# A change to a kernel

A Trainium2 kernel in raw Bass. Each change is traced through the code before it is run; then its result is given, and at the end why.

## The inputs

From the reference program:

~~~python
kernel_name = 'mk_xattn_ffn_d1_seqx_r8_b2b9db'
~~~

The reference program's inputs, by name, type and shape:

~~~text
x: float32 [8, 128, 512]
ctx_4096: float32 [8, 128, 512]
mask_BxSxS2_ff0: float32 [8, 128, 128]
L0_xattn_wq: float32 [512, 4096]
L0_xattn_wk: float32 [512, 1024]
L0_xattn_wv: float32 [512, 1024]
L0_xattn_wo: float32 [4096, 512]
L0_ffn_gate_w: int32 [512, 1792]
L0_ffn_gate_z: int32 [4, 1792]
L0_ffn_gate_s: float32 [4, 1792]
L0_ffn_up_w: int32 [512, 1792]
L0_ffn_up_z: int32 [4, 1792]
L0_ffn_up_s: float32 [4, 1792]
L0_ffn_down_w: int32 [1792, 512]
L0_ffn_down_z: int32 [14, 512]
L0_ffn_down_s: float32 [14, 512]
~~~

## The kernel

This version passes the check below. Parts that the changes do not touch are left out, as marked.

~~~python
from contextlib import ExitStack
import numpy as np
import concourse.bass as bass
from concourse import mybir
F32 = mybir.dt.float32
F32R = mybir.dt.float32r
I32 = mybir.dt.int32
ALU = mybir.AluOpType
ACT = mybir.ActivationFunctionType
RMAX = bass.bass_isa.ReduceOp.max
P = 128
B = 8
SEQ = 128
DM = 512
KT = DM // P
DK = 128
GROUPS = 8
HPG = 4
HB = B // 2
TOK = HB * SEQ
TILES = GROUPS * B
FF = 1792
FT = FF // (2 * P)
NW = 6
EPS = 1e-5
ROPE_BASE = 10000.0
SCALE = float(DK) ** -0.5
CHUNKS = 6
POS_K, POS_V = 0, 5
# ... lines 30 to 35 stand in the diff
    e.wait_ge(sem, value)
def build(nc, x, ctx, mask, wq, wk, wv, wo, gate_w, gate_z, gate_s, up_w, up_z, up_s,
          down_w, down_z, down_s, cos_in, sin_in, out):
    with ExitStack() as top:
        def sb(stack, name, shape, dt=F32):
            return stack.enter_context(nc.sbuf_tensor(name, shape, dt))
        def sem(name):
            return top.enter_context(nc.semaphore(name))
        acc = sb(top, "acc", [P, B, DM])
        xT_hi = sb(top, "xT_hi", [P, KT, B * SEQ], F32R)
        xT_lo = sb(top, "xT_lo", [P, KT, B * SEQ], F32R)
        Qf = sb(top, "Qf", [P, 2, HB, HPG, SEQ])
        stage = Qf[:, 1].rearrange("p b h q -> p b (h q)")
        cosT = sb(top, "cosT", [P, SEQ])
        sinT = sb(top, "sinT", [P, SEQ])
        ident = sb(top, "ident", [P, P])
        ones = sb(top, "ones", [P, P], F32R)
        ones_f = sb(top, "ones_f", [P, P])
# ... lines 54 to 60 stand in the diff
            cT_hi = sb(a, "cT_hi", [P, KT, B * SEQ], F32R)
            cT_lo = sb(a, "cT_lo", [P, KT, B * SEQ], F32R)
            W_hi = sb(a, "W_hi", [P, CHUNKS, KT, DK], F32R)
# ... lines 64 to 80 stand in the diff
            P_lo = sb(a, "P_lo", [P, 2, HPG * SEQ], F32R)
            seed = sb(a, "seed", [P, HPG * SEQ])
            nrec = sb(a, "nrec", [P, HPG * SEQ])
            O_hi = sb(a, "O_hi", [P, HPG * SEQ], F32R)
            O_lo = sb(a, "O_lo", [P, HPG * SEQ], F32R)
        mask_raw = (seed, nrec)
        with ExitStack() as f:
            F_w = sb(f, "F_w", [P, NW, DM])
            F_z = sb(f, "F_z", [P, NW, DM], I32)
            F_s = sb(f, "F_s", [P, NW, DM])
            G_hi = sb(f, "G_hi", [P, NW, DM], F32R)
            G_lo = sb(f, "G_lo", [P, NW, DM], F32R)
            sg = sb(f, "sg", [P, TOK])
            hf = sb(f, "hf", [P, TOK])
            h_hi = sb(f, "h_hi", [P, 2, B * SEQ], F32R)
# ... lines 96 to 109 stand in the diff
        s_wo_raw, s_wo_hi, s_wo_lo = sem("s_wo_raw"), sem("s_wo_hi"), sem("s_wo_lo")
        s_proj, s_rot, s_roped = sem("s_proj"), sem("s_rot"), sem("s_roped")
        s_rope_cos, s_rope_sin = sem("s_rope_cos"), sem("s_rope_sin")
        s_khi, s_klo = sem("s_khi"), sem("s_klo")
        s_vcopy, s_vt, s_vhi, s_vlo = sem("s_vcopy"), sem("s_vt"), sem("s_vhi"), sem("s_vlo")
        s_qhi, s_qlo, s_qlo_first = sem("s_qhi"), sem("s_qlo"), sem("s_qlo_first")
        s_scores, s_masked, s_max_go = sem("s_scores"), sem("s_masked"), sem("s_max_go")
        s_max, s_shift = sem("s_max"), sem("s_shift")
        s_exp, s_phi, s_plo = sem("s_exp"), sem("s_phi"), sem("s_plo")
        s_sum, s_pv, s_ln, s_seed = sem("s_sum"), sem("s_pv"), sem("s_ln"), sem("s_seed")
        s_newton, s_on, s_ohi, s_olo = sem("s_newton"), sem("s_on"), sem("s_ohi"), sem("s_olo")
        s_op, s_acc = sem("s_op"), sem("s_acc")
        s_fin = [sem(f"s_fin{m}") for m in range(NW)]
        s_fsub, s_fmul, s_fhi, s_flo = sem("s_fsub"), sem("s_fmul"), sem("s_fhi"), sem("s_flo")
        s_gu, s_silu, s_h, s_hhi, s_hlo = sem("s_gu"), sem("s_silu"), sem("s_h"), sem("s_hhi"), sem("s_hlo")
        s_down, s_facc, s_out = sem("s_down"), sem("s_facc"), sem("s_out")
# ... lines 126 to 141 stand in the diff
        wk_v = wk.rearrange("(t p) n -> p t n", p=P)
        wv_v = wv.rearrange("(t p) n -> p t n", p=P)
        wo_v = wo.rearrange("(h p) n -> p h n", p=DK)
# ... lines 145 to 148 left out
        def by_batch(ap):
            return ap.rearrange("p (b q) -> p b q", b=HB)
# ... lines 151 to 157 left out
        def _(sp):
            def load_piece(group, pos):
                wait_pos(sp, s_wlo, CHUNKS * group + pos - 1)
                if pos == POS_K:
                    src = wk_v[:, :, bass.ds(group * DK, DK)]
                elif pos == POS_V:
                    src = wv_v[:, :, bass.ds(group * DK, DK)]
                else:
                    src = wq_v[:, :, bass.ds((group * HPG + HEAD_OF[pos]) * DK, DK)]
                sp.dma_start(W_raw[:, pos % 2], src).then_inc(s_raw[pos % 2], 16)
            def load_wo(group):
                wait_pos(sp, s_wo_lo, HPG * group)
# ... lines 170 to 185 stand in the diff
                what, b = JOBS[n]
                if what == "c":
                    sp.wait_ge(s_job, staged_before(n) + 1)
                    sp.dma_start(stage_of(n), ctx[b]).then_inc(s_c[b - HB], 16)
# ... lines 190 to 193 left out
            def load_ffn(t, m):
                if m < 4:
                    w_v, z, s = (gate_v, gate_z, gate_s) if m % 2 == 0 else (up_v, up_z, up_s)
                    col = t * (2 * P) + (m // 2) * P
                    sp.dma_start(F_w[:, m, :].bitcast(I32).rearrange("p (t n) -> p t n", t=KT),
                                 w_v[:, :, bass.ds(col, P)]).then_inc(s_fin[m], 16)
                    for dst, src in ((F_z, z), (F_s, s)):
                        sp.dma_start(dst[:, m, :].rearrange("p (t n) -> p t n", t=KT),
                                     src[:, bass.ds(col, P)].partition_broadcast(P)).then_inc(s_fin[m], 16)
# ... lines 203 to 221 left out
        def _(pool):
# ... lines 223 to 236 left out
            def tile(g, k, last=False):
# ... lines 238 to 243 left out
                nc.gpsimd.tensor_tensor(sc[:, k % 2, :], sc[:, k % 2, :], smax[:, :],
                                        ALU.subtract).then_inc(s_shift, 1)
# ... lines 246 to 257 left out
                    tile(g, k)
            for k in range(B):
                tile(GROUPS - 1, k, last=True)
# ... lines 261 to 268 stand in the diff
                for m in (0, 1):
                    scale_piece(t + 1, m)
            for m in (2, 3, 4, 5):
                scale_piece(FT - 1, m)
        @block.scalar
# ... lines 274 to 280 stand in the diff
                else:
                    dst = cT_hi if what == "c" else xT_hi
                    nc.scalar.copy(dst[:, :, b * SEQ:(b + 1) * SEQ], by_batch(bank)).then_inc(s_job_hi, 1)
            def whi(group, pos):
                act.wait_ge(s_raw[pos % 2], (group * 3 + pos // 2 + 1) * 16)
                wait_pos(act, s_proj, CHUNKS * (2 * group - 1) + pos + 1)
                nc.scalar.copy(W_hi[:, pos], W_raw[:, pos % 2]).then_inc(s_whi, 1)
            def wo_hi_part(group, h):
                act.wait_ge(s_wo_raw, group * 16 + 16)
                wait_pos(act, s_op, group * B)
                nc.scalar.copy(wo_hi[:, h, :], wo_raw[:, h, :]).then_inc(s_wo_hi, 1)
            def swap_halves(unit, pos, buf):
                r = unit * 5 + pos
                act.wait_ge(s_proj, unit * CHUNKS + pos + 1)
                wait_pos(act, s_roped, r - 1)
                rot_v = rot[:, (buf + pos) % 2, :]
                bank, H = ps[:, BANK_PROJ + pos % 2, :], DK // 2
                nc.scalar.copy(rot_v[0:H, :], bank[H:DK, :])
                nc.scalar.copy(rot_v[H:DK, :], bank[0:H, :]).then_inc(s_rot, 1)
            def khi(unit, buf):
                act.wait_ge(s_roped, unit * 5 + 1)
                wait_pos(act, s_scores, unit * HB - HB)
                nc.scalar.copy(K_hi[:, buf].rearrange("p b q -> p (b q)"), kvf[:, :]).then_inc(s_khi, 1)
# ... lines 304 to 311 left out
            def qhi(s, unit, k):
                act.wait_ge(s_roped, unit * 5 + 5)
                wait_pos(act, s_scores, s - 1)
                nc.scalar.copy(Q_hi[:, k % 2, :],
                               Qf[:, (k // HB) % 2, k % HB].rearrange("p h q -> p (h q)")).then_inc(s_qhi, 1)
            def ohi(s):
                act.wait_ge(s_on, s + 1)
                wait_pos(act, s_op, s)
                nc.scalar.copy(O_hi[:, :], nrec[:, :]).then_inc(s_ohi, 1)
            def probs(s, k):
                act.wait_ge(s_shift, s + 1)
                nc.scalar.activation(sc[:, k % 2, :], sc[:, k % 2, :], ACT.Exp).then_inc(s_exp, 1)
                act.wait_ge(s_exp, s + 1)
                wait_pos(act, s_pv, s - 1)
                nc.scalar.copy(P_hi[:, k % 2, :], sc[:, k % 2, :]).then_inc(s_phi, 1)
            def recip_seed(s):
                act.wait_ge(s_sum, s + 1)
                wait_pos(act, s_newton, s * 2)
# ... lines 330 to 335 stand in the diff
                i = k % HB
                projecting = not (last and k >= HB)
                if not (first and k < 1):
# ... lines 339 to 346 left out
                if i < 2:
                    qhi(s + 2, g * 2 + k // HB, k + 2)
                if projecting:
# ... lines 350 to 355 stand in the diff
                    qhi(s + 1, nxt, k + 1)
                    qhi(s + 2, nxt, k + 2)
                if not (first and k < 1):
                    recip_seed(s - 1)
                if projecting and i == HB - 1:
                    vcopy(nxt)
# ... lines 362 to 386 stand in the diff
                for k in range(B):
# ... lines 388 to 434 stand in the diff
        @block.vector
        def _(dve):
            chain = [0]
            def link(ins):
                chain[0] += 1
# ... lines 440 to 470 stand in the diff
                    dve.wait_ge(s_job, staged_before(n) + 1)
                nc.vector.tensor_scalar(stage_of(n), acc[:, b, :], mv[:, b, 0:1], rstd[:, b:b + 1],
                                        ALU.subtract, ALU.mult).then_inc(s_xn, 1)
            def job_lo(n):
                what, b = JOBS[n]
                if what == "m":
                    return
# ... lines 478 to 484 stand in the diff
                bank = by_batch(ps[:, BANK_PROJ + pos % 2, :])
                dst = by_batch(kvf[:, :]) if pos == POS_K else Qf[:, buf, :, HEAD_OF[pos], :]
                rot_v = by_batch(rot[:, (buf + pos) % 2, :])
                dve.wait_ge(s_rot, r + 1)
                if pos == POS_K:
                    wait_pos(dve, s_vt, unit)
                else:
                    wait_pos(dve, s_qlo, (unit - 1) * (HB - 1))
                nc.vector.tensor_tensor(dst, bank, cos_b, ALU.mult).then_inc(s_rope_cos, 1)
                nc.vector.tensor_tensor(rot_v, rot_v, sin_b, ALU.mult).then_inc(s_rope_sin, 1)
                dve.wait_ge(s_rope_cos, r + 1)
                dve.wait_ge(s_rope_sin, r + 1)
                nc.vector.tensor_tensor(dst, dst, rot_v, ALU.add).then_inc(s_roped, 1)
# ... lines 498 to 523 left out
            def normalised_output(s):
                dve.wait_ge(s_seed, s + 1)
                wait_pos(dve, s_olo, s)
                nc.vector.tensor_tensor(nrec[:, :], ps[:, BANK_SUM, :], seed[:, :], ALU.mult).then_inc(s_newton, 1)
                dve.wait_ge(s_newton, s * 2 + 1)
                nc.vector.scalar_tensor_tensor(out=nrec[:, :], in0=nrec[:, :], scalar=-2.0, in1=seed[:, :],
                                               op0=ALU.add, op1=ALU.mult).then_inc(s_newton, 1)
                dve.wait_ge(s_newton, s * 2 + 2)
                dve.wait_ge(s_pv, s + 1)
                nc.vector.scalar_tensor_tensor(out=nrec[:, :], in0=ps[:, BANK_PV, :], scalar=-1.0, in1=nrec[:, :],
                                               op0=ALU.mult, op1=ALU.mult).then_inc(s_on, 1)
            def olo(s):
                dve.wait_ge(s_ohi, s + 1)
                nc.vector.tensor_tensor(O_lo[:, :], nrec[:, :], O_hi[:, :].bitcast(F32),
                                        ALU.subtract).then_inc(s_olo, 1)
            def add_attention(s, k):
                dve.wait_ge(s_op, s + 1)
                wait_pos(dve, s_acc, s - 3)
                nc.vector.tensor_tensor(acc[:, k, :], ps[:, BANK_OP, :], acc[:, k, :], ALU.add).then_inc(s_acc, 1)
            def wo_lo_part(group, h):
# ... lines 544 to 549 stand in the diff
                i = k % HB
                projecting = not (last and k >= HB)
                masked(s, k)
                if not (first and k < 1):
                    plo(s - 1, k - 1)
                if not (first and k < 2):
                    olo(s - 2)
                if k == 2:
                    for h in range(HPG):
# ... lines 559 to 601 stand in the diff
                for k in range(B):
# ... lines 603 to 629 stand in the diff
            def add_ffn(t, half):
                for b in range(HB):
                    dve.wait_ge(s_down, t * B + half * HB + b + 1)
                    wait_pos(dve, s_facc, t * B + half * HB + b - 3)
# ... lines 634 to 649 stand in the diff
                flo(t, 5)
                if not last:
                    fsub(t + 1, 0)
                    fsub(t + 1, 1)
                h_mul(t, 2)
                h_split(t, 2)
# ... lines 656 to 678 stand in the diff
            step(FT - 1, last=True)
# ... lines 680 to 691 stand in the diff
                if what == "c":
                    pe.wait_ge(s_c[b % HB], 16 * (b // HB + 1))
                elif what == "m":
# ... lines 695 to 706 stand in the diff
                pe.wait_ge(s_wlo, (unit - half) * (CHUNKS // 2) + pos + 1)
                before = pos - 2
                if before >= 0:
                    read_chunk_wait(pe, unit, before)
                elif not (isinstance(unit, int) and unit == 0):
                    read_chunk_wait(pe, unit - 1, before + CHUNKS)
                src_hi, src_lo = (cT_hi, cT_lo) if pos in (POS_K, POS_V) else (xT_hi, xT_lo)
                cols = slice(half * TOK, (half + 1) * TOK)
                split_product(ps[:, BANK_PROJ + pos % 2, :],
                              [(W_hi[:, pos, t, :], W_lo[:, pos, t, :], src_hi[:, t, cols], src_lo[:, t, cols])
                               for t in range(KT)]).then_inc(s_proj, 1)
            def transpose_v(unit):
                pe.wait_ge(s_vcopy, unit + 1)
                wait_pos(pe, s_vlo, unit)
                for b in range(HB):
                    last = nc.tensor.transpose(ps[:, BANK_VT, b * DK:(b + 1) * DK],
                                               kvf[:, b * SEQ:(b + 1) * SEQ], ident[:, :])
                last.then_inc(s_vt, 1)
            def scores(s, unit, k):
# ... lines 726 to 729 left out
                else:
                    pe.wait_ge(s_qlo, unit * (HB - 1) + k % HB)
# ... lines 732 to 735 left out
            def sum_and_pv(s, unit, k):
                buf = (k // HB) % 2
                pe.wait_ge(s_plo, s + 1)
                wait_pos(pe, s_on, s)
                nc.tensor.matmul(ps[:, BANK_SUM, :], ones[:, :], P_lo[:, k % 2, :], start=True, stop=False)
                nc.tensor.matmul(ps[:, BANK_SUM, :], ones[:, :], P_hi[:, k % 2, :], start=False,
                                 stop=True).then_inc(s_sum, 1)
                if k % HB == 0:
                    pe.wait_ge(s_vlo, unit + 1)
                split_product(ps[:, BANK_PV, :],
                              [(V_hi[:, buf, k % HB, :], V_lo[:, buf, k % HB, :],
# ... lines 747 to 758 stand in the diff
                i = k % HB
                projecting = not (last and k >= HB)
                scores(s, g * 2 + k // HB, k)
                if i == 0:
                    transpose_v(g * 2 + k // HB)
# ... lines 764 to 783 stand in the diff
            with pe.Fori(1, GROUPS - 1) as g:
                for k in range(B):
# ... lines 786 to 799 stand in the diff
                for m, bank in ((2 * i2, BANK_GATE), (2 * i2 + 1, BANK_UP)):
                    last = split_product(ps[:, bank + q % 2, :],
                                         [(G_hi[:, m, k * P:(k + 1) * P], G_lo[:, m, k * P:(k + 1) * P],
                                           xT_hi[:, k, cols], xT_lo[:, k, cols]) for k in range(KT)])
# ... lines 804 to 824 stand in the diff
            down(FT - 1, 1)
_INS = ["x", "ctx_4096", "mask_BxSxS2_ff0", "L0_xattn_wq", "L0_xattn_wk", "L0_xattn_wv", "L0_xattn_wo",
# ... lines 827 to 850 left out
~~~

## The check

Each version is built for the chip and then run in the instruction-level simulator with its race detector on. The run must end, and the outputs must be finite and agree with the reference within bounds. A version can fail by a data race, a semaphore race, a deadlock, NaN or inf, wrong values, a read of memory that it has not written, or a refusal by the build. The simulator fills memory that was never written with NaN and refuses most reads of bytes that still belong to an earlier tile. The race detector takes semaphore waits and drains, with what follows from them, as order. Queue order serves between TensorE's matmuls and transposes, except in the row-tile case below; on another engine it does not order a compute instruction's write after an earlier compute instruction's read, whatever the distance. It also counts as data races, when nothing orders them, two engines on one PSUM bank and 32-partition quadrant, reads included; two matmuls from different row tiles of one tiling mode into one bank and quadrant; and two Pool instructions in which different Q7 cores both read or both write the same 16 partitions, the cores being counted from each operand's start partition. A wait on an engine's compute instruction covers its earlier compute instructions. Most reads of SBUF or PSUM bytes last written under another tensor's name are refused, padding included.

## Change 1, to the kernel above

~~~diff
--- before.py
+++ after.py
@@ -30,6 +30,7 @@
 HEAD_OF = {1: 0, 2: 1, 3: 2, 4: 3}
 CHUNKS_AT = ((0, 1), (2, 3), (4,), (5,))
 CONVERT_AT = {1: (0, 1), 2: (2, 3), 3: (4,), 4: (5,)}
+FIRST_FINAL = TILES - B
 def wait_pos(e, sem, value):
     if isinstance(value, int) and value <= 0:
         return
@@ -54,7 +55,7 @@
         bn = sb(top, "bn", [P, B, 6])
         mv = sb(top, "mv", [P, B, 2])
         veps = sb(top, "veps", [P, B])
-        sd = sb(top, "sd", [P, B])
+        lnv = sb(top, "lnv", [P, B])
         rstd = sb(top, "rstd", [P, B])
         nt = sb(top, "nt", [P, B])
         with ExitStack() as a:
@@ -64,17 +65,17 @@
             W_lo = sb(a, "W_lo", [P, CHUNKS, KT, DK], F32R)
             W_raw = sb(a, "W_raw", [P, 2, KT, DK])
             wo_raw = sb(a, "wo_raw", [P, HPG, DM])
+            rot = sb(a, "rot", [P, 2, TOK])
+            kvf = sb(a, "kvf", [P, TOK])
+            K_hi = sb(a, "K_hi", [P, 2, HB, SEQ], F32R)
+            K_lo = sb(a, "K_lo", [P, 2, HB, SEQ], F32R)
             wo_hi = sb(a, "wo_hi", [P, HPG, DM], F32R)
             wo_lo = sb(a, "wo_lo", [P, HPG, DM], F32R)
             Q_hi = sb(a, "Q_hi", [P, 2, HPG * SEQ], F32R)
             Q_lo = sb(a, "Q_lo", [P, 2, HPG * SEQ], F32R)
-            K_hi = sb(a, "K_hi", [P, 2, HB, SEQ], F32R)
-            K_lo = sb(a, "K_lo", [P, 2, HB, SEQ], F32R)
             V_hi = sb(a, "V_hi", [P, 2, HB, DK], F32R)
             V_lo = sb(a, "V_lo", [P, 2, HB, DK], F32R)
             maskT = sb(a, "maskT", [P, B, SEQ])
-            kvf = sb(a, "kvf", [P, TOK])
-            rot = sb(a, "rot", [P, 2, TOK])
             sc = sb(a, "sc", [P, 2, HPG * SEQ])
             smax = sb(a, "smax", [P, HPG * SEQ])
             P_hi = sb(a, "P_hi", [P, 2, HPG * SEQ], F32R)
@@ -96,14 +97,13 @@
             h_lo = sb(f, "h_lo", [P, 2, B * SEQ], F32R)
         ps = top.enter_context(nc.psum_tensor("ps", [P, 8, 512], F32))
         BANK_PROJ, BANK_SC, BANK_PV, BANK_SUM, BANK_OP, BANK_VT = 0, 2, 4, 5, 6, 7
-        JOB_BANKS = (2, 3, 4, 5)
         BANK_GATE, BANK_UP, BANK_DOWN = 0, 2, 4
         s_const, s_ident, s_ones_f, s_ones = sem("s_const"), sem("s_ident"), sem("s_ones_f"), sem("s_ones")
-        s_rstd = sem("s_rstd")
+        s_var, s_lnv, s_rseed, s_rstd = sem("s_var"), sem("s_lnv"), sem("s_rseed"), sem("s_rstd")
         s_x = [sem(f"s_x{b}") for b in range(B)]
         s_c = [sem(f"s_c{b}") for b in range(HB)]
         s_m = [sem(f"s_m{b}") for b in range(2)]
-        s_chain, s_sqrt, s_xn = sem("s_chain"), sem("s_sqrt"), sem("s_xn")
+        s_chain, s_xn = sem("s_chain"), sem("s_xn")
         s_job, s_job_hi, s_job_lo = sem("s_job"), sem("s_job_hi"), sem("s_job_lo")
         s_raw = [sem("s_raw0"), sem("s_raw1")]
         s_whi, s_wlo = sem("s_whi"), sem("s_wlo")
@@ -126,16 +126,24 @@
         JOBS = [("c", b) for b in range(HB)] + [("x", b) for b in range(HB)] + [("m", 0)]
         FIRST_JOBS = len(JOBS)
         JOBS += [("c", b) for b in range(HB, B)] + [("x", b) for b in range(HB, B)] + [("m", 1)]
+        SECOND_X = FIRST_JOBS + HB
         ATT_JOBS = len(JOBS)
         JOBS += [("y", b) for b in range(B)]
         def lo_jobs(n):
             return sum(what != "m" for what, _ in JOBS[:n])
-        STAGED = [n for n, (what, _) in enumerate(JOBS) if what != "m"]
+        JOB_BANK = [2, 3, 4, 5] * 3 + [2] + [3, 4, 5, 6, 3] + [0, 1, 7, 1] + [4, 5, 7, 6]
+        def bank_before(n):
+            first = 0 if n < ATT_JOBS else ATT_JOBS
+            same = [m for m in range(first, n) if JOB_BANK[m] == JOB_BANK[n]]
+            return same[-1] if same else None
         def stage_of(n):
-            return stage[:, STAGED.index(n) % 4, :]
+            what, b = JOBS[n]
+            if what == "y":
+                return Qf[:, b // HB, b % HB].rearrange("p h q -> p (h q)")
+            return stage[:, b % HB, :]
         def staged_before(n):
-            k = STAGED.index(n) - 4
-            return STAGED[k] if k >= 0 else None
+            same = [m for m in range(n) if JOBS[m][0] != "m" and JOBS[m][1] % HB == JOBS[n][1] % HB]
+            return same[-1] if same and JOBS[n][0] != "y" else None
         def normalised_before(n):
             return sum(what in "xy" for what, _ in JOBS[:n])
         wq_v = wq.rearrange("(t p) n -> p t n", p=P)
@@ -170,16 +178,19 @@
                 sp.dma_start(wo_raw[:, :, :], wo_v[:, bass.ds(group * HPG, HPG), :]).then_inc(s_wo_raw, 16)
             for b in range(HB):
                 sp.dma_start(stage[:, b, :], ctx[b]).then_inc(s_c[b], 16)
+            load_piece(0, 0)
+            for b in range(HB):
+                sp.dma_start(acc[:, b, :], x[b]).then_inc(s_x[b], 16)
             sp.dma_start(cosT[:, :], cos_in).then_inc(s_const, 16)
             sp.dma_start(sinT[:, :], sin_in).then_inc(s_const, 16)
-            for pos in (0, 1):
+            for pos in (1, 2):
                 load_piece(0, pos)
-            for b in range(B):
+            for b in range(HB, B):
                 sp.dma_start(acc[:, b, :], x[b]).then_inc(s_x[b], 16)
             for half in range(2):
                 sp.dma_start(mask_raw[half][:, :].rearrange("p (b k) -> p b k", b=HB),
                              mask[half * HB:(half + 1) * HB].rearrange("b q k -> q b k")).then_inc(s_m[half], 16)
-            for pos in range(2, CHUNKS):
+            for pos in range(3, CHUNKS):
                 load_piece(0, pos)
             load_wo(0)
             for n in range(FIRST_JOBS, ATT_JOBS):
@@ -261,8 +272,6 @@
             def scale_piece(t, m):
                 pool.wait_ge(s_fsub, t * NW + m + 1)
                 nc.gpsimd.tensor_tensor(F_w[:, m, :], F_w[:, m, :], F_s[:, m, :], ALU.mult).then_inc(s_fmul, 1)
-            for m in (0, 1):
-                scale_piece(0, m)
             with pool.Fori(0, FT - 1) as t:
                 for m in (2, 3, 4, 5):
                     scale_piece(t, m)
@@ -274,7 +283,7 @@
         def _(act):
             def job(n):
                 what, b = JOBS[n]
-                bank = ps[:, JOB_BANKS[n % 4], :]
+                bank = ps[:, JOB_BANK[n], :]
                 act.wait_ge(s_job, n + 1)
                 if what == "m":
                     nc.scalar.copy(maskT[:, b * HB:(b + 1) * HB, :], by_batch(bank)).then_inc(s_job_hi, 1)
@@ -330,6 +339,19 @@
                 nc.scalar.activation(seed[:, :], ps[:, BANK_SUM, :], ACT.Ln).then_inc(s_ln, 1)
                 act.wait_ge(s_ln, s + 1)
                 nc.scalar.activation(seed[:, :], seed[:, :], ACT.Exp, scale=-1.0).then_inc(s_seed, 1)
+            def inverse_deviation_seed(m):
+                cols = slice((m % 2) * HB, (m % 2 + 1) * HB)
+                act.wait_ge(s_var, m + 1)
+                nc.scalar.activation(lnv[:, cols], veps[:, cols], ACT.Ln).then_inc(s_lnv, 1)
+                act.wait_ge(s_lnv, m + 1)
+                nc.scalar.activation(rstd[:, cols], lnv[:, cols], ACT.Exp, scale=-0.5).then_inc(s_rseed, 1)
+            def fhi(t, m):
+                act.wait_ge(s_fmul, t * NW + m + 1)
+                if m < 4:
+                    wait_pos(act, s_gu, t * 4 - 1 + m // 2)
+                else:
+                    wait_pos(act, s_down, t * B)
+                nc.scalar.copy(G_hi[:, m, :], F_w[:, m, :]).then_inc(s_fhi, 1)
             def tile(g, k, first=False, last=False):
                 s = g * B + k
                 nxt = g * 2 + k // HB + 1
@@ -350,6 +372,9 @@
                     for pos in CHUNKS_AT[i]:
                         if pos != POS_V:
                             swap_halves(nxt, pos, (k // HB + 1) % 2)
+                        if first and k == 0 and pos == POS_K:
+                            for n in range(SECOND_X, ATT_JOBS):
+                                job(n)
                     if i == 1:
                         khi(nxt, (k // HB + 1) % 2)
                 if i == HB - 1 and not (last and k == B - 1):
@@ -362,25 +387,30 @@
                 if not last:
                     for pos in CONVERT_AT.get(k, ()):
                         whi(g + 1, pos)
-            act.wait_ge(s_chain, 2 * B + 1)
-            nc.scalar.activation(sd[:, :], veps[:, :], ACT.Sqrt).then_inc(s_sqrt, 1)
-            act.preload_act_table_set("natural_log_exp_and_others")
             act.wait_ge(s_ones_f, 1)
             nc.scalar.copy(ones[:, :], ones_f[:, :]).then_inc(s_ones, 1)
-            for n in range(FIRST_JOBS):
+            for n in range(HB):
                 job(n)
-                if n < CHUNKS:
-                    whi(0, n)
-            for pos in (0, 1):
+                if n == 1:
+                    whi(0, 0)
+            whi(0, 1)
+            inverse_deviation_seed(0)
+            for n in range(HB, 2 * HB):
+                job(n)
+            whi(0, 2)
+            swap_halves(0, POS_K, 0)
+            job(2 * HB)
+            whi(0, 3)
+            khi(0, 0)
+            for pos in (1, 2, 3, 4):
                 swap_halves(0, pos, 0)
-            khi(0, 0)
-            for pos in (2, 3, 4):
-                swap_halves(0, pos, 0)
+                job(FIRST_JOBS + pos - 1)
+                if pos + 3 < CHUNKS:
+                    whi(0, pos + 3)
             vcopy(0)
-            for n in range(FIRST_JOBS, ATT_JOBS):
-                job(n)
             qhi(0, 0, 0)
             qhi(1, 0, 1)
+            inverse_deviation_seed(1)
             for k in range(B):
                 tile(0, k, first=True)
             with act.Fori(1, GROUPS - 1) as g:
@@ -388,47 +418,45 @@
                     tile(g, k)
             for k in range(B):
                 tile(GROUPS - 1, k, last=True)
+            inverse_deviation_seed(2)
+            fhi(0, 0)
+            fhi(0, 1)
+            for n in range(ATT_JOBS, ATT_JOBS + HB):
+                job(n)
             probs(TILES - 1, B - 1)
             ohi(TILES - 2)
             recip_seed(TILES - 1)
+            fhi(0, 2)
+            fhi(0, 3)
             ohi(TILES - 1)
-            act.wait_ge(s_chain, 2 * (2 * B + 1) + 4)
-            nc.scalar.activation(sd[:, :], veps[:, :], ACT.Sqrt).then_inc(s_sqrt, 1)
+            inverse_deviation_seed(3)
             act.preload_act_table_set("silu_and_others")
-            def fhi(t, m):
-                act.wait_ge(s_fmul, t * NW + m + 1)
-                if m < 4:
-                    wait_pos(act, s_gu, t * 4 - 2 + 2 * (m // 2))
-                else:
-                    wait_pos(act, s_down, t * B)
-                nc.scalar.copy(G_hi[:, m, :], F_w[:, m, :]).then_inc(s_fhi, 1)
             def silu(t, q):
                 act.wait_ge(s_gu, t * 4 + q + 1)
                 wait_pos(act, s_h, t * 4 + q)
                 nc.scalar.activation(sg[:, :], ps[:, BANK_GATE + q % 2, :], ACT.Silu).then_inc(s_silu, 1)
             def hhi(t, q):
-                i2, half = q // 2, q % 2
+                half, i2 = q // 2, q % 2
                 act.wait_ge(s_h, t * 4 + q + 1)
                 wait_pos(act, s_down, t * B - HB + half * HB)
                 nc.scalar.copy(h_hi[:, i2, half * TOK:(half + 1) * TOK], hf[:, :]).then_inc(s_hhi, 1)
-            def step(t, last=False):
+            def step(t, first=False, last=False):
                 for q in range(4):
                     silu(t, q)
                     hhi(t, q)
-                    if q == 0:
+                    if q == 0 and not first:
                         fhi(t, 2)
                         fhi(t, 3)
+                    if q == 0 and first:
+                        for n in range(ATT_JOBS + HB, len(JOBS)):
+                            job(n)
                     if q == 1:
                         fhi(t, 4)
                         fhi(t, 5)
                     if q == 2 and not last:
                         fhi(t + 1, 0)
                         fhi(t + 1, 1)
-            for m in (0, 1):
-                fhi(0, m)
-            for n in range(ATT_JOBS, len(JOBS)):
-                job(n)
-            step(0)
+            step(0, first=True)
             with act.Fori(1, FT - 1) as t:
                 step(t)
             step(FT - 1, last=True)
@@ -440,31 +468,29 @@
                 ins.then_inc(s_chain, 1)
             def settle():
                 dve.wait_ge(s_chain, chain[0])
-            def statistics(second):
-                for b in range(B):
-                    if second:
-                        if b == 0:
-                            dve.wait_ge(s_acc, TILES)
-                    else:
-                        dve.wait_ge(s_x[b], 16)
-                    link(nc.vector.bn_stats(bn[:, b, :], acc[:, b, :]))
+            def statistics(b, second=True):
+                if second:
+                    dve.wait_ge(s_acc, FIRST_FINAL + b + 1)
+                else:
+                    dve.wait_ge(s_x[b], 16)
+                link(nc.vector.bn_stats(bn[:, b, :], acc[:, b, :]))
                 settle()
-                for b in range(B):
-                    link(nc.vector.bn_aggr(mv[:, b, :], bn[:, b, :]))
+                link(nc.vector.bn_aggr(mv[:, b, :], bn[:, b, :]))
+            def variance(m):
+                cols = slice((m % 2) * HB, (m % 2 + 1) * HB)
                 settle()
-                link(nc.vector.tensor_scalar(veps[:, :], mv[:, :, 1], EPS, None, ALU.add))
-            def inverse_deviation(count):
-                dve.wait_ge(s_sqrt, count)
-                link(nc.vector.reciprocal(rstd[:, :], sd[:, :]))
+                nc.vector.tensor_scalar(veps[:, cols], mv[:, cols, 1], EPS, None, ALU.add).then_inc(s_var, 1)
+            def inverse_deviation(m):
+                cols = slice((m % 2) * HB, (m % 2 + 1) * HB)
+                dve.wait_ge(s_rseed, m + 1)
+                link(nc.vector.tensor_tensor(nt[:, cols], rstd[:, cols], rstd[:, cols], ALU.mult))
                 settle()
-                link(nc.vector.tensor_tensor(nt[:, :], rstd[:, :], rstd[:, :], ALU.mult))
+                link(nc.vector.tensor_tensor(nt[:, cols], nt[:, cols], veps[:, cols], ALU.mult))
                 settle()
-                link(nc.vector.tensor_tensor(nt[:, :], nt[:, :], veps[:, :], ALU.mult))
+                link(nc.vector.tensor_scalar(nt[:, cols], nt[:, cols], -0.5, 1.5, ALU.mult, ALU.add))
                 settle()
-                link(nc.vector.tensor_scalar(nt[:, :], nt[:, :], -0.5, 1.5, ALU.mult, ALU.add))
-                settle()
-                nc.vector.tensor_tensor(rstd[:, :], rstd[:, :], nt[:, :], ALU.mult).then_inc(s_rstd, 1)
-                dve.wait_ge(s_rstd, count)
+                nc.vector.tensor_tensor(rstd[:, cols], rstd[:, cols], nt[:, cols], ALU.mult).then_inc(s_rstd, 1)
+                dve.wait_ge(s_rstd, m + 1)
             def normalise(n):
                 b = JOBS[n][1]
                 if staged_before(n) is not None:
@@ -478,7 +504,7 @@
                 hi, lo = (cT_hi, cT_lo) if what == "c" else (xT_hi, xT_lo)
                 cols = slice(b * SEQ, (b + 1) * SEQ)
                 dve.wait_ge(s_job_hi, n + 1)
-                nc.vector.tensor_tensor(lo[:, :, cols], by_batch(ps[:, JOB_BANKS[n % 4], :]),
+                nc.vector.tensor_tensor(lo[:, :, cols], by_batch(ps[:, JOB_BANK[n], :]),
                                         hi[:, :, cols].bitcast(F32), ALU.subtract).then_inc(s_job_lo, 1)
             def rope(unit, pos, buf):
                 r = unit * 5 + pos
@@ -544,6 +570,17 @@
                 dve.wait_ge(s_wo_hi, group * HPG + h + 1)
                 nc.vector.tensor_tensor(wo_lo[:, h, :], wo_raw[:, h, :], wo_hi[:, h, :].bitcast(F32),
                                         ALU.subtract).then_inc(s_wo_lo, 1)
+            def fsub(t, m):
+                dve.wait_ge(s_fin[m], t * 48 + 48)
+                nc.vector.tensor_tensor(F_w[:, m, :], F_w[:, m, :].bitcast(I32), F_z[:, m, :],
+                                        ALU.subtract).then_inc(s_fsub, 1)
+            def flo(t, m):
+                dve.wait_ge(s_fhi, t * NW + m + 1)
+                nc.vector.tensor_tensor(G_lo[:, m, :], F_w[:, m, :], G_hi[:, m, :].bitcast(F32),
+                                        ALU.subtract).then_inc(s_flo, 1)
+            def fscale(m):
+                dve.wait_ge(s_fsub, m + 1)
+                nc.vector.tensor_tensor(F_w[:, m, :], F_w[:, m, :], F_s[:, m, :], ALU.mult).then_inc(s_fmul, 1)
             def tile(g, k, first=False, last=False):
                 s = g * B + k
                 nxt = g * 2 + k // HB + 1
@@ -559,43 +596,55 @@
                         wo_lo_part(g, h)
                 if not (first and k < 3):
                     add_attention(s - 3, (k - 3) % B)
+                    if last and k >= 3:
+                        statistics(k - 3)
                 if i == 0:
                     vlo(g * 2 + k // HB, k // HB)
+                if first and k == 0:
+                    for n in range(SECOND_X, SECOND_X + HB):
+                        normalise(n)
                 if projecting:
                     for pos in CHUNKS_AT[i]:
                         if pos != POS_V:
                             rope(nxt, pos, (k // HB + 1) % 2)
+                        if first and k == 0 and pos == POS_K:
+                            for n in range(SECOND_X, SECOND_X + HB):
+                                job_lo(n)
                     if i == 1:
                         klo(nxt, (k // HB + 1) % 2)
                 if i == HB - 1 and not (last and k == B - 1):
                     qlo_first(s + 1, nxt, k + 1)
+                if last and k == 5:
+                    fsub(0, 0)
+                if last and k == 6:
+                    variance(2)
+                    fscale(0)
+                    fsub(0, 1)
+                if last and k == 7:
+                    fscale(1)
                 if not (first and k < 1):
                     normalised_output(s - 1)
-            statistics(False)
             for n in range(HB):
                 job_lo(n)
-            inverse_deviation(1)
-            for n in range(HB, FIRST_JOBS):
-                if JOBS[n][0] == "x":
-                    normalise(n)
-            for n in range(HB, FIRST_JOBS):
+            for b in range(HB):
+                statistics(b, second=False)
+            variance(0)
+            inverse_deviation(0)
+            for n in range(HB, 2 * HB):
+                normalise(n)
+            for n in range(HB, 2 * HB):
                 job_lo(n)
             dve.wait_ge(s_const, 32)
             rope(0, 0, 0)
-            rope(0, 1, 0)
             klo(0, 0)
-            for pos in (2, 3, 4):
+            for pos in (1, 2, 3, 4):
                 rope(0, pos, 0)
-            for n in range(FIRST_JOBS, ATT_JOBS):
-                if JOBS[n][0] == "c":
-                    job_lo(n)
-            for n in range(FIRST_JOBS, ATT_JOBS):
-                if JOBS[n][0] == "x":
-                    normalise(n)
-            for n in range(FIRST_JOBS, ATT_JOBS):
-                if JOBS[n][0] == "x":
-                    job_lo(n)
+                job_lo(FIRST_JOBS + pos - 1)
             qlo_first(0, 0, 0)
+            for b in range(HB, B):
+                statistics(b, second=False)
+            variance(1)
+            inverse_deviation(1)
             for k in range(B):
                 tile(0, k, first=True)
             with dve.Fori(1, GROUPS - 1) as g:
@@ -603,27 +652,39 @@
                     tile(g, k)
             for k in range(B):
                 tile(GROUPS - 1, k, last=True)
+            inverse_deviation(2)
+            dve.wait_ge(s_qlo, (2 * GROUPS - 1) * (HB - 1))
+            for n in range(ATT_JOBS, ATT_JOBS + HB):
+                normalise(n)
+            flo(0, 0)
+            flo(0, 1)
+            for n in range(ATT_JOBS, ATT_JOBS + HB):
+                job_lo(n)
             plo(TILES - 1, B - 1)
             olo(TILES - 2)
             add_attention(TILES - 3, B - 3)
+            statistics(B - 3)
+            fsub(0, 2)
+            fsub(0, 3)
+            normalised_output(TILES - 1)
             add_attention(TILES - 2, B - 2)
-            normalised_output(TILES - 1)
+            statistics(B - 2)
             olo(TILES - 1)
+            flo(0, 2)
+            flo(0, 3)
             add_attention(TILES - 1, B - 1)
-            def fsub(t, m):
-                dve.wait_ge(s_fin[m], t * 48 + 48)
-                nc.vector.tensor_tensor(F_w[:, m, :], F_w[:, m, :].bitcast(I32), F_z[:, m, :],
-                                        ALU.subtract).then_inc(s_fsub, 1)
-            def flo(t, m):
-                dve.wait_ge(s_fhi, t * NW + m + 1)
-                nc.vector.tensor_tensor(G_lo[:, m, :], F_w[:, m, :], G_hi[:, m, :].bitcast(F32),
-                                        ALU.subtract).then_inc(s_flo, 1)
+            statistics(B - 1)
+            variance(3)
+            inverse_deviation(3)
+            dve.wait_ge(s_qlo, 2 * GROUPS * (HB - 1))
+            for n in range(ATT_JOBS + HB, len(JOBS)):
+                normalise(n)
             def h_mul(t, q):
                 dve.wait_ge(s_silu, t * 4 + q + 1)
                 wait_pos(dve, s_hlo, t * 4 + q)
                 nc.vector.tensor_tensor(hf[:, :], ps[:, BANK_UP + q % 2, :], sg[:, :], ALU.mult).then_inc(s_h, 1)
             def h_split(t, q):
-                i2, cols = q // 2, slice((q % 2) * TOK, (q % 2 + 1) * TOK)
+                i2, cols = q % 2, slice((q // 2) * TOK, (q // 2 + 1) * TOK)
                 dve.wait_ge(s_hhi, t * 4 + q + 1)
                 nc.vector.tensor_tensor(h_lo[:, i2, cols], hf[:, :], h_hi[:, i2, cols].bitcast(F32),
                                         ALU.subtract).then_inc(s_hlo, 1)
@@ -634,16 +695,21 @@
                     nc.vector.tensor_tensor(acc[:, half * HB + b, :], ps[:, BANK_DOWN + b, :],
                                             acc[:, half * HB + b, :], ALU.add).then_inc(s_facc, 1)
             def step(t, first=False, last=False):
-                fsub(t, 2)
-                fsub(t, 3)
+                if not first:
+                    fsub(t, 2)
+                    fsub(t, 3)
                 h_mul(t, 0)
                 h_split(t, 0)
-                flo(t, 2)
-                flo(t, 3)
+                if first:
+                    for n in range(ATT_JOBS + HB, len(JOBS)):
+                        job_lo(n)
+                else:
+                    flo(t, 2)
+                    flo(t, 3)
+                fsub(t, 4)
+                fsub(t, 5)
                 if not first:
                     add_ffn(t - 1, 1)
-                fsub(t, 4)
-                fsub(t, 5)
                 h_mul(t, 1)
                 h_split(t, 1)
                 flo(t, 4)
@@ -656,23 +722,9 @@
                 if not last:
                     flo(t + 1, 0)
                     flo(t + 1, 1)
+                add_ffn(t, 0)
                 h_mul(t, 3)
                 h_split(t, 3)
-                add_ffn(t, 0)
-            statistics(True)
-            fsub(0, 0)
-            fsub(0, 1)
-            inverse_deviation(2)
-            for n in range(ATT_JOBS, ATT_JOBS + HB):
-                normalise(n)
-            for n in range(ATT_JOBS, ATT_JOBS + HB):
-                job_lo(n)
-            flo(0, 0)
-            flo(0, 1)
-            for n in range(ATT_JOBS + HB, len(JOBS)):
-                normalise(n)
-            for n in range(ATT_JOBS + HB, len(JOBS)):
-                job_lo(n)
             step(0, first=True)
             with dve.Fori(1, FT - 1) as t:
                 step(t)
@@ -680,12 +732,12 @@
             add_ffn(FT - 1, 1)
         @block.tensor
         def _(pe):
-            def split_product(bank, terms):
+            def split_product(bank, terms, start=True, stop=True):
                 n = len(terms)
                 for t, (l_hi, l_lo, r_hi, r_lo) in enumerate(terms):
-                    nc.tensor.matmul(bank, l_lo, r_hi, start=(t == 0), stop=False)
+                    nc.tensor.matmul(bank, l_lo, r_hi, start=(start and t == 0), stop=False)
                     nc.tensor.matmul(bank, l_hi, r_lo, start=False, stop=False)
-                    last = nc.tensor.matmul(bank, l_hi, r_hi, start=False, stop=(t == n - 1))
+                    last = nc.tensor.matmul(bank, l_hi, r_hi, start=False, stop=(stop and t == n - 1))
                 return last
             def job(n):
                 what, b = JOBS[n]
@@ -695,12 +747,12 @@
                     pe.wait_ge(s_m[b], 16)
                 else:
                     pe.wait_ge(s_xn, normalised_before(n) + 1)
-                if n >= 4:
-                    pe.wait_ge(s_job_hi, n - 3)
-                    pe.wait_ge(s_job_lo, lo_jobs(n - 3))
+                if bank_before(n) is not None:
+                    pe.wait_ge(s_job_hi, bank_before(n) + 1)
+                    pe.wait_ge(s_job_lo, lo_jobs(bank_before(n) + 1))
                 src = mask_raw[b][:, :] if what == "m" else stage_of(n)
                 for t in range(4):
-                    last = nc.tensor.transpose(ps[:, JOB_BANKS[n % 4], t * P:(t + 1) * P],
+                    last = nc.tensor.transpose(ps[:, JOB_BANK[n], t * P:(t + 1) * P],
                                                src[:, t * P:(t + 1) * P], ident[:, :])
                 last.then_inc(s_job, 1)
             def project(unit, pos, half):
@@ -747,12 +799,14 @@
                                 P_hi[:, k % 2, :], P_lo[:, k % 2, :])]).then_inc(s_pv, 1)
             def output_projection(s, group, k):
                 pe.wait_ge(s_olo, s + 1)
-                if k == 0:
-                    pe.wait_ge(s_wo_lo, group * HPG + HPG)
                 wait_pos(pe, s_acc, s)
-                split_product(ps[:, BANK_OP, :],
-                              [(O_hi[:, h * SEQ:(h + 1) * SEQ], O_lo[:, h * SEQ:(h + 1) * SEQ],
-                                wo_hi[:, h, :], wo_lo[:, h, :]) for h in range(HPG)]).then_inc(s_op, 1)
+                for h in range(HPG):
+                    if k == 0:
+                        pe.wait_ge(s_wo_lo, group * HPG + h + 1)
+                    O_h, O_l = O_hi[:, h * SEQ:(h + 1) * SEQ], O_lo[:, h * SEQ:(h + 1) * SEQ]
+                    last = split_product(ps[:, BANK_OP, :], [(O_h, O_l, wo_hi[:, h, :], wo_lo[:, h, :])],
+                                         start=(h == 0), stop=(h == HPG - 1))
+                last.then_inc(s_op, 1)
             def tile(g, k, first=False, last=False):
                 s = g * B + k
                 nxt = g * 2 + k // HB + 1
@@ -764,20 +818,30 @@
                 if projecting:
                     for pos in CHUNKS_AT[i]:
                         project(nxt, pos, (k // HB + 1) % 2)
+                        if first and k == 0 and pos == POS_K:
+                            for n in range(SECOND_X, ATT_JOBS):
+                                job(n)
+                            pe.wait_ge(s_job_hi, ATT_JOBS)
+                            pe.wait_ge(s_job_lo, lo_jobs(ATT_JOBS))
                 if not (first and k < 1):
                     sum_and_pv(s - 1, g * 2 + (k - 1) // HB, (k - 1) % B)
                 if not (first and k < 2):
                     output_projection(s - 2, g if k >= 2 else g - 1, (k - 2) % B)
             pe.wait_ge(s_ident, 2)
-            for n in range(FIRST_JOBS):
+            for n in range(HB):
                 job(n)
-            pe.wait_ge(s_job_lo, lo_jobs(FIRST_JOBS))
-            for pos in range(CHUNKS):
+            pe.wait_ge(s_job_lo, HB)
+            project(0, POS_K, 0)
+            for n in range(HB, 2 * HB):
+                job(n)
+            pe.wait_ge(s_job_lo, 2 * HB)
+            project(0, 1, 0)
+            job(2 * HB)
+            for pos in range(2, CHUNKS):
+                job(FIRST_JOBS + pos - 2)
                 project(0, pos, 0)
-            for n in range(FIRST_JOBS, ATT_JOBS):
-                job(n)
-            pe.wait_ge(s_job_lo, lo_jobs(ATT_JOBS))
-            pe.wait_ge(s_job_hi, ATT_JOBS)
+            pe.wait_ge(s_job_hi, SECOND_X)
+            pe.wait_ge(s_job_lo, lo_jobs(SECOND_X))
             pe.wait_ge(s_ones, 1)
             for k in range(B):
                 tile(0, k, first=True)
@@ -786,14 +850,8 @@
                     tile(g, k)
             for k in range(B):
                 tile(GROUPS - 1, k, last=True)
-            sum_and_pv(TILES - 1, 2 * GROUPS - 1, B - 1)
-            output_projection(TILES - 2, GROUPS - 1, B - 2)
-            output_projection(TILES - 1, GROUPS - 1, B - 1)
-            for n in range(ATT_JOBS, len(JOBS)):
-                job(n)
-            pe.wait_ge(s_job_lo, lo_jobs(len(JOBS)))
             def gate_up(t, q):
-                i2, half = q // 2, q % 2
+                half, i2 = q // 2, q % 2
                 pe.wait_ge(s_flo, t * NW + 2 * i2 + 2)
                 wait_pos(pe, s_h, t * 4 + q - 1)
                 cols = slice(half * TOK, (half + 1) * TOK)
@@ -804,21 +862,32 @@
                 last.then_inc(s_gu, 1)
             def down(t, half):
                 pe.wait_ge(s_flo, t * NW + NW)
-                pe.wait_ge(s_hlo, t * 4 + 3 + half)
+                pe.wait_ge(s_hlo, t * 4 + 2 * half + 2)
                 for b in range(HB):
                     wait_pos(pe, s_facc, t * B + half * HB + b - 3)
                     rows = slice(half * TOK + b * SEQ, half * TOK + (b + 1) * SEQ)
                     split_product(ps[:, BANK_DOWN + b, :],
                                   [(h_hi[:, i2, rows], h_lo[:, i2, rows], G_hi[:, 4 + i2, :], G_lo[:, 4 + i2, :])
                                    for i2 in range(2)]).then_inc(s_down, 1)
+            for n in range(ATT_JOBS, ATT_JOBS + HB):
+                job(n)
+            sum_and_pv(TILES - 1, 2 * GROUPS - 1, B - 1)
+            output_projection(TILES - 2, GROUPS - 1, B - 2)
+            pe.wait_ge(s_job_lo, lo_jobs(ATT_JOBS + HB))
+            gate_up(0, 0)
+            output_projection(TILES - 1, GROUPS - 1, B - 1)
+            gate_up(0, 1)
+            for n in range(ATT_JOBS + HB, len(JOBS)):
+                job(n)
+            pe.wait_ge(s_job_lo, lo_jobs(len(JOBS)))
             def step(t, first=False):
-                gate_up(t, 0)
                 if not first:
+                    gate_up(t, 0)
                     down(t - 1, 1)
-                gate_up(t, 1)
+                    gate_up(t, 1)
                 gate_up(t, 2)
+                down(t, 0)
                 gate_up(t, 3)
-                down(t, 0)
             step(0, first=True)
             with pe.Fori(1, FT) as t:
                 step(t)
~~~

### Trace

1. Hunks in order.
   - `FIRST_FINAL` is 56. `sd` becomes `lnv`. rot, kvf, K_hi and K_lo move up in stack `a`.
   - Semaphores s_var, s_lnv and s_rseed are added; s_sqrt goes.
   - `JOB_BANK`, `bank_before`, `stage_of` and `staged_before` replace the modulo-4 scheme.
   - SP: x, mask and weight loads are reordered.
   - Pool: scaling of pieces (0,0) and (0,1) is removed.
   - ACT: the Sqrt becomes Ln/Exp, jobs are interleaved, the `fhi` waits change, and q is remapped to (half, i2).
   - DVE: statistics per batch, halves of variance, `fscale`, early FFN pieces, and add_ffn moves.
   - PE: jobs are interleaved, wo waits are per head, gate_up starts before the attention tail ends, and down(t,0) comes before gate_up(t,3).

2. Job table. The list has 12+1+5+4+4 = 26 entries. c0-3 use 2,3,4,5; x0-3 the same; m0 (n=8) uses 2; c4-7 (9..12) use 3,4,5,2; x4-7 (13..16) use 3,4,5,6; m1 (17) uses 3; y0-3 use 0,1,7,1; y4-7 use 4,5,7,6. SECOND_X = 13, ATT_JOBS = 18. The count matches JOBS.

3. Does the prologue cycle? SP `load_piece(0, 5)` waits s_wlo>=4 and ctx4 follows it. Chunk 3 needs ACT `whi(0, 3)`, issued after job 8 and before job 9. Job 8 needs the m0 mask, issued before piece 3, and PE issues it before job 9. Piece 3 needs s_wlo>=2, and `whi(0, 1)` precedes inverse_deviation_seed(0). PE project(0,3) needs the reader of chunk 1; ACT runs swap(0,1) after khi, which needs only rope(0,0). Job 12 in bank 2 waits s_job_hi>=9 and s_job_lo>=8, both already reached. No cycle.

4. Stage reuse. staged_before(9)=4, so SP waits s_job>=5; x4 (n=13) waits s_job>=10. Rope(1,1) writes Qf[:,1], which is the stage. DVE runs job_lo(13..16) between rope(1,0), which writes kvf, and rope(1,1). job_lo(16) waits s_job_hi>=17, which follows PE's transpose. Closed.

5. Tile (0,0).
   - PE runs scores into bank 2, transpose_v, project(1,0), jobs 13..17, then waits 18/16.
   - Bank 2: the earlier `wait_ge(s_job_hi, SECOND_X)` with lo 12 covers job 12.
   - Job 17 in bank 3 waits hi>=14 and lo 13. DVE reaches job_lo(13) after rope(1,0), which needs swap(1,0); ACT issues that before its jobs, from s_proj 7.
   - Normalise precedes the rope, so s_xn 5..8 arrive. vlo(0) needs ACT's vhi, which must lie in lines 339-346, before the jobs, as every later line of that tile function is printed.
   - Scores(1) in bank 3 comes after hi 18. maskT's first half is covered by hi 13 before scores(0), and its second half by hi 18 before k=4.

6. Does the mask source get overwritten? seed is read by job 8, nrec by job 17. The first Ln write to seed waits s_sum, and the nrec write waits s_seed; both follow those PE reads.

7. LayerNorm. veps is written with s_var; ACT waits m+1, Ln, s_lnv, Exp, s_rseed. DVE's square waits s_rseed, and each nt step settles. At m=2 ACT rewrites rstd[:,0:4]; s_var>=3 covers DVE's earlier reads. lnv columns are rewritten only after the same wait. bn and mv rewrites follow the wait on DVE's own s_acc. In the last group, k=3 adds tile 56, giving s_acc=57=56+0+1; k=7 does batch 4 and the tail 5,6,7. variance(2) at k=6 follows statistics(3). Exp(-0.5 ln v) plus one Newton step keeps the accuracy.

8. Overlay bytes.
   - Stack f: F_w 0, F_z 12288, F_s 24576, G_hi 36864, G_lo 49152, sg 61440, hf 63488, h_hi 65536, h_lo 73728, end 81920.
   - Stack a: cT to 32768, W_hi to 45056, W_lo to 57344, W_raw to 61440, wo_raw to 69632, rot to 73728, kvf to 75776, K_hi to 79872, K_lo to 83968, then wo_hi.
   - The still live wo_hi, wo_lo, V, sc, P and O lie above 81920.
   - G covers W_hi, W_lo and W_raw; ACT's vcopy(15) has waited for s_proj 96.
   - sg and hf cover wo_raw, whose readers finished before s_wo_lo. h_lo covers kvf, K_hi and K_lo; the last scores precede masked(63) on DVE.
   - The SP guard of the first FFN loads is left out. It was written for the same F span, but DVE now blocks on these loads at k=5.

9. s_fmul has two incrementers. DVE gives 1 and 2; Pool's third waits s_fsub>=3, from fsub(0,2), behind fscale(1) on DVE. The values are ordered, and Pool's loop starts at m=2.

10. Is Qf free for y? y0-3 write Qf[:,0] after s_qlo>=45, which is 15 units of 3. y4-7 wait for 48. qlo_first reads precede scores that DVE later waited on.

11. Tail.
   - PE jobs 18..20 need s_xn 9..11. Banks 0 and 1 were read by ropes and vcopy; bank 7 by vlo(15), waited at s=60. Job 21 waits for job 19's readers. DVE flo(0,0) needs fhi(0,0), which ACT issues before its jobs; no cycle.
   - PE then runs sum_and_pv(63), projection(62), gate_up(0,0) in banks 0 and 2 after lo 20. Bank 2's last reader is masked(62).
   - gate_up(0,1) wants s_flo>=4: fsub(0,2), Pool, fhi(0,2), flo. ACT places fhi(0,2) before ohi(63), and DVE's fsub precedes normalised_output(63). `wait_pos(act, s_gu, ...)` is 0. Runs.
   - Jobs 22..25: bank 4 and 5 readers precede olo(63); bank 7 waits job 20; bank 6 waits s_xn 16, after add_attention(63).

12. FFN step 0. ACT silu, hhi, then jobs 22..25; DVE h_mul, h_split, then job_lo. gate_up(0,1) was issued before the jobs and gate_up(0,2) reads xT's second half after lo 24. Consistent.

13. Middle trip t=3. fhi(4,0) waits s_gu>=15, gate_up(3,2), the last reader of pieces 0 and 1. fhi(3,2) waits 12, gate_up(2,3). down(3,0) wants hlo>=14, after q=0,1 of half 0. hhi(3,0) waits s_down>=20, down(2,0); hhi(3,2) waits 24. add_ffn(2,1) follows h_split(3,0), with down(2,1) after gate_up(3,0). add_ffn(3,0) precedes h_mul(3,3), and PE issues down(3,0) without needing q=3. Bank wait 24+b-3 releases the previous half. The last trip t=6 ends with down(6,1) and add_ffn(6,1).

14. The projection accumulates with start only at h=0 and stop at h=3, so the first-matmul flag clears the bank once, as the Trainium skill's page on PSUM demands. The removed table preload leaves loads to the builder; the ScalarE page says its compiler pass puts one before each activation needing it.

15. Weighing: nothing traced fails. The riskiest access is gate_up(0,0) over banks 0 and 2 during the attention tail, closed by `pe.wait_ge(s_job_lo, lo_jobs(ATT_JOBS + HB))` and the earlier s_plo wait. The residual doubt is the unseen SP guard. The forecast is a pass.

Verdict before the run: it passes the check (chance of passing: 82 in 100).

### Result

The version passed the check.

## Why change 1 passed

A near version failed with a data race:

~~~text
RaceCondition: Single-core race (core 0)
READ(acc) without proper synchronization with prior op WRITE(acc) which is DVE instruction #776, but this READ is only synchronized with DVE instructions through #772.
Prior Instruction I-2337 : DVE TensorTensor wait:S[s_acc]>=53 out=[dt.float32@acc_set:[[4096, 128], [1, 512]]] in=[dt.float32@ps_set+3072:[[4096, 128], [1, 512]], dt.float32@acc_set:[[4096, 128], [1, 512]]] op=AluOpType.add  update:S[s_acc]++1
Current Instruction I-2338 : DVE BNStats out=[dt.float32@bn_set:[[48, 128], [1, 6]]] in=[dt.float32@acc_set:[[4096, 128], [1, 512]]]  update:S[s_chain]++1
~~~

From that version to this one:

~~~diff
--- before.py
+++ after.py
@@ -469,5 +469,9 @@
             def settle():
                 dve.wait_ge(s_chain, chain[0])
-            def statistics(b):
+            def statistics(b, second=True):
+                if second:
+                    dve.wait_ge(s_acc, FIRST_FINAL + b + 1)
+                else:
+                    dve.wait_ge(s_x[b], 16)
                 link(nc.vector.bn_stats(bn[:, b, :], acc[:, b, :]))
                 settle()
@@ -624,6 +628,5 @@
                 job_lo(n)
             for b in range(HB):
-                dve.wait_ge(s_x[b], 16)
-                statistics(b)
+                statistics(b, second=False)
             variance(0)
             inverse_deviation(0)
@@ -640,6 +643,5 @@
             qlo_first(0, 0, 0)
             for b in range(HB, B):
-                dve.wait_ge(s_x[b], 16)
-                statistics(b)
+                statistics(b, second=False)
             variance(1)
             inverse_deviation(1)
~~~

The version holds because each second-pass batch waits for its own final sum. In the last group `if last and k >= 3: statistics(k - 3)` stands directly behind `add_attention(s - 3, (k - 3) % B)`. Both are VectorE instructions on `acc[:, b, :]`. At k=3 the add is tile 56, batch 0. Its increment brings s_acc to 57, and `dve.wait_ge(s_acc, FIRST_FINAL + b + 1)` asks for 56+0+1=57 before `bn_stats` reads. Batch 7 in the tail asks for 64.

The near version's `statistics(b)` had no such wait. Its message names that pair: the prior TensorTensor waits `S[s_acc]>=53`, which is `s - 3` for tile 56, and the next instruction, BNStats, reads acc while synchronised only through #772, not #776.

The rule is that VectorE queue order does not make a same-engine read after write safe. The message shows the checker applying it. The VectorE skill page reports stale reads measured on trn2 between consecutive ops with no semaphore. The passing kernel before the change was protected by `dve.wait_ge(s_acc, TILES)`, before all its second-pass statistics. The near version on a chip: not run.

The trace in hindsight. The forecast was right. Step 7 decided it, with "k=3 adds tile 56, giving s_acc=57=56+0+1". The recount agrees. The step matched the number but neither quoted the wait nor named the `bn_stats` read of acc as the hazard, and step 15 ranked gate_up(0,0) as riskiest instead. 

Steps 5 (vhi), 8 (the vcopy and masked waits, the SP guard) and 10 (where qlo_first reads) rest on left-out lines. Step 8 also does not mention that h_hi, 65536 to 73728, covers rot as well as the end of wo_raw. The pass settles the doubt about the SP guard for the checker only.

To carry over. When a per-batch read is moved to directly behind the VectorE instruction that writes the same tensor, check that a semaphore wait or an explicit drain stands between them and that a wait's value counts that batch's own last write.
